# A change to a kernel

A Trainium2 kernel in Tile. Each change is traced through the code before it is run; then its result is given, and at the end why.

## The inputs

From the reference program:

~~~python
kernel_name = 'mk_gnn_preln_d1_gnn_r8_3d1fe4'
_drawn_inputs = setup_inputs
def setup_inputs(seed: int=0):
    np.random.seed(seed)
    _w = jnp.asarray
    def _rec_inputs():
        import jax
        import jax.numpy as jnp
        _gk = jax.random.key(seed)
        x = -0.0002117 + 1 * jax.random.normal(jax.random.fold_in(_gk, 1), (12500, 256), jnp.float32)
        src = jax.random.randint(jax.random.fold_in(_gk, 2), (200000,), 0, 12500, jnp.int32)
        dst = jax.random.randint(jax.random.fold_in(_gk, 3), (200000,), 0, 12500, jnp.int32)
        _o = jnp.argsort(dst, stable=True)
        src = src[_o]
        dst = dst[_o]
        return (x, src, dst)
    x, src, dst = _rec_inputs()
    def _L0_gnn_setup():
        import jax, jax.numpy as jnp
        import numpy as np
        N = 12500
        D = 256
        E = 37500
        BN_EPS = 1e-05
        def _batchnorm(x, gamma, beta):
            mean = jnp.mean(x, axis=0)
            var = jnp.var(x, axis=0)
            return (x - mean) * jax.lax.rsqrt(var + BN_EPS) * gamma + beta
        key = jax.random.key(seed)
        ks = jax.random.split(key, 8)
        h = jax.random.normal(ks[0], (N, D), dtype=jnp.float32)
        edge_index = jax.random.randint(ks[1], (2, E), 0, N, dtype=jnp.int64)
        W1 = jax.random.normal(ks[2], (D, 2 * D), dtype=jnp.float32) / np.sqrt(D)
        b1 = jnp.zeros((2 * D,), dtype=jnp.float32)
        g1 = jnp.ones((2 * D,), dtype=jnp.float32)
        bt1 = jnp.zeros((2 * D,), dtype=jnp.float32)
        W2 = jax.random.normal(ks[3], (2 * D, D), dtype=jnp.float32) / np.sqrt(2 * D)
        b2 = jnp.zeros((D,), dtype=jnp.float32)
        g2 = jnp.ones((D,), dtype=jnp.float32)
        bt2 = jnp.zeros((D,), dtype=jnp.float32)
        eps_gin = jnp.zeros((), dtype=jnp.float32)
        return {'h': h, 'edge_index': edge_index, 'W1': W1, 'b1': b1, 'g1': g1, 'bt1': bt1, 'W2': W2, 'b2': b2, 'g2': g2, 'bt2': bt2, 'eps_gin': eps_gin}
    _L0_gnn_all = _L0_gnn_setup()
    _L0_gnn_in = {k: v for k, v in _L0_gnn_all.items() if k in ('W1', 'b1', 'g1', 'bt1', 'W2', 'b2', 'g2', 'bt2', 'eps_gin')}
    del _L0_gnn_all
    return {'x': x, 'src': src, 'dst': dst, 'L0_gnn_W1': _L0_gnn_in['W1'], 'L0_gnn_b1': _L0_gnn_in['b1'], 'L0_gnn_g1': _L0_gnn_in['g1'], 'L0_gnn_bt1': _L0_gnn_in['bt1'], 'L0_gnn_W2': _L0_gnn_in['W2'], 'L0_gnn_b2': _L0_gnn_in['b2'], 'L0_gnn_g2': _L0_gnn_in['g2'], 'L0_gnn_bt2': _L0_gnn_in['bt2'], 'L0_gnn_eps_gin': _L0_gnn_in['eps_gin']}
def setup_inputs(seed=0):
    import zlib
    import numpy as np
    out = dict(_drawn_inputs(seed))
    spreads = {'L0_gnn_b1': (0.0, 0.8),
     'L0_gnn_g1': (1.0, 0.2),
     'L0_gnn_bt1': (0.0, 0.302),
     'L0_gnn_b2': (0.0, 0.8),
     'L0_gnn_g2': (1.0, 0.2),
     'L0_gnn_bt2': (0.0, 0.1)}
    factors = {}
    for name, (base, spread) in spreads.items():
        noise = np.random.default_rng([zlib.crc32(name.encode()), seed]).standard_normal(out[name].shape)
        drawn = base * np.exp(spread * noise) if base else spread * noise
        out[name] = jnp.asarray(drawn.astype(out[name].dtype))
    for name, factor in factors.items():
        out[name] = (out[name] * factor).astype(out[name].dtype)
    return out
~~~

## The kernel

This version passes the check below. Parts that the changes do not touch are left out, as marked.

~~~python
import collections
import functools
from contextlib import ExitStack
import concourse.bass as bass
import concourse.tile as tile
from concourse import mybir
from concourse._compat import with_exitstack
F32 = mybir.dt.float32
F32R = mybir.dt.float32r
F8 = mybir.dt.float8e4
I32 = mybir.dt.int32
AF = mybir.ActivationFunctionType
OP = mybir.AluOpType
PSUM = bass.MemoryType.PSUM
DRAM = bass.MemoryType.DRAM
P = 128
R = 4
EPS = 1e-5
GT = 10
MARGIN = 64
AHEAD = 4
LEAD = 34
EARLY = 2
FRONT = 2
RING = 3
LOW = 8
HIGH = 4
XIN = 1
SETS = 2
JOINT = 12
WIN = 12
BLK = 8
PACE = 2
RINGS = 10
BUSY = 12500
# ... lines 36 to 44 stand in the diff
CLOSE = 5
@with_exitstack
def kernel_body(
    ctx: ExitStack,
    tc: tile.TileContext,
    x: bass.AP,
    src: bass.AP,
    dst: bass.AP,
    w1: bass.AP,
    b1: bass.AP,
    g1: bass.AP,
    bt1: bass.AP,
    w2: bass.AP,
    b2: bass.AP,
    g2: bass.AP,
    bt2: bass.AP,
    eps_gin: bass.AP,
    out: bass.AP,
):
    nc = tc.nc
    N, D = x.shape
    E = src.shape[0]
    H = w1.shape[1]
    DC = D // P
    HC = H // P
    CH = P * R
    NCH = -(-N // CH)
    assert N % R == 0 and E // P >= LEAD * GT
    chunks = []
    for g in range(NCH):
        rows = min(CH, N - g * CH)
        chunks.append((g * CH, rows // R))
    NTILE = -(-E // P)
    full_tiles = E // P
    left = E - full_tiles * P
    NG = -(-NTILE // GT)
    assert max(LEAD, NCH) < NG - CLOSE
    STEP = -(-N * P * GT // E)
    few = range(LEAD, LEAD + FEW)
    LINE = NG - SETS * JOINT - FEW
    LAST = LINE - CLOSE
    ENTER = [LAST - 1 - JOINT // (2 * PACE)]
    ENTER = [(LEAD * (SETS - 1 - z) + ENTER[0] * (z + 1)) // SETS for z in range(SETS)]
    UNTIL = ENTER[-1]
    ENTER = [e - EASE for e in ENTER]
    zones = [range(ENTER[z] + FEW + z * JOINT, ENTER[z] + FEW + (z + 1) * JOINT) for z in range(SETS)]
    kinds = [*zones, few]
    counted = [i for zone in kinds for i in zone]
    line = [i for i in range(NG) if i not in counted]
    pos = {i: k for k, i in enumerate(line)}
    NT = len(counted) * GT
    ROWS = GT * WIN
    assert ENTER[0] > LEAD + 4 and 2 * FEW * R <= BLK * 2 and FEW <= 2 and GT * WIN <= P and zones[-1][-1] < NG - CLOSE - 2
    WIDE = P + 2 * MARGIN
    NBLK = -(-max(NTILE, NG * GT) // P)
    PU = -(-max(NTILE, NG * GT) // NBLK)
    consts = ctx.enter_context(tc.tile_pool(name="consts", bufs=1))
    dram = ctx.enter_context(tc.tile_pool(name="dram", bufs=1, space=DRAM))
    h_tab = dram.tile([N, 2 * D], F32, name="h_tab")
    h_one = dram.tile([N, D], F32, name="h_one")
    def move(eng, sb, table, g, store):
        n0, w = chunks[g]
        full = w - w % 16
        for p0, p1 in ((0, full), (full, w)):
            if p0 == p1:
                continue
            side = table[n0 + p0 * R : n0 + p1 * R, :].rearrange("(p c) d -> p c d", c=R)
            if store:
                eng.dma_start(side, sb[p0:p1])
            else:
                eng.dma_start(sb[p0:p1], side)
    jp = consts.tile([P, P], I32, name="jp")
    nc.gpsimd.iota(jp, pattern=[[1, P]], base=0, channel_multiplier=-1)
    ident = consts.tile([P, P], F32, name="ident")
    diagonal = nc.vector.tensor_scalar(ident, jp, 0.0, None, op0=OP.is_equal)
    ones = consts.tile([P, 1], F32, name="ones")
    nc.vector.memset(ones, 1.0)
    epst = consts.tile([P, 1], F32, name="epst")
    nc.vector.memset(epst, EPS)
    srcT = consts.tile([P, NBLK * P], I32, name="srcT")
# ... lines 125 to 342 left out
    def fast():
# ... lines 344 to 352 left out
        def carry(eng, sb, table, g, store):
            n0 = chunks[g][0]
            for c0, c1, rows in pieces(g):
# ... lines 356 to 358 left out
                if store:
                    eng.dma_start(side, sb[:rows, c0:c1, :])
                else:
                    eng.dma_start(sb[:rows, c0:c1, :], side)
        with ExitStack() as fs:
# ... lines 364 to 372 left out
            with ExitStack() as es:
# ... lines 374 to 416 left out
                alone = {GAP + 2 + GAP * k: k for k in range(ALONE)}
                assert ALONE <= VN and 2 * GAP > GAP + 2 and GAP * ASK >= P and max(alone) < LEAD - AHEAD - 1
# ... lines 419 to 517 left out
                    rs = sel.tile([P, n], F32, name="rs" + tag, bufs=3)
                    nc.vector.reciprocal(rs, sd)
                    nb = sel.tile([P, n], F32, name="nb" + tag, bufs=3)
                    nc.vector.scalar_tensor_tensor(nb, st[:, :, 1], -1.0, rs, op0=OP.mult, op1=OP.mult)
                    scaled[tag, k] = rs, nb
                def relus(v, rows, to, tag, k):
                    rs, nb = scaled.pop((tag, k))
                    for c in reversed(range(rows)):
                        nc.scalar.activation(
                            slot(to, c), slot(v, c), AF.Relu, bias=nb[:, c : c + 1], scale=rs[:, c : c + 1]
                        )
                def relu_of(t, f):
                    part = t[:, f % DC, :]
                    nc.scalar.activation(part, part, AF.Relu, bias=of1[:, f : f + 1], scale=sc1[:, f : f + 1])
                xts, hts, pcs = {}, {}, {}
                def x_chunk(g):
                    if g >= NCH:
                        return
                    n = chunks[g][1] * R
                    xts[g] = x_places[g % 4]
                    if n < CH:
                        nc.vector.memset(xts[g], 0.0)
                    carry(nc.sync, xts[g], x, g, store=False)
                def look_chunk(g):
                    look(((0, R, xts[g]),), -(-len(parts[g]) // 2), "c", g)
                def h_chunk(g):
                    hts[g] = h_places[g % 3]
                    n = len(parts[g])
                    relus(((0, R, xts.pop(g)),), n, ((0, R, hts[g]),), "c", g)
                    nc.scalar.copy(both_place[:, :n, 0, :].bitcast(F32R), hts[g][:, :n, :])
                    x_chunk(g + 3)
                def h_halves(g):
                    n = len(parts[g])
                    for c in range(n):
                        nc.vector.scalar_tensor_tensor(
                            both_place[:, c, 1, :].bitcast(F32R), hts[g][:, c, :], 1.0, both_place[:, c, 0, :],
                            op0=OP.mult, op1=OP.subtract,
                        )
                    carry(nc.sync, both_place.rearrange("p c k d -> p c (k d)"), h_tab, g, store=True)
                def turn(g):
                    ht = hts.pop(g)
                    pcs[g] = []
                    for d in range(DC):
                        ph = banks["t"].tile([P, CH], F32, name="ph")
                        for c in range(len(parts[g])):
                            nc.tensor.transpose(
                                ph[:, c * P : (c + 1) * P], ht[:, c, d * P : (d + 1) * P], ident
                            )
                        pcs[g].append(ph)
                def turn_out(g):
                    n = chunks[g][1] * R
                    hc = col_places[g % 2]
                    for d, ph in enumerate(pcs.pop(g)):
                        if d % 2:
                            nc.scalar.copy(hc[:, d, :n], ph[:, :n])
                        else:
                            nc.vector.tensor_copy(hc[:, d, :n], ph[:, :n])
                    nc.sync.dma_start(h_cols[g, :, :, :n], hc[:, :, :n])
                numbers = vrows.bitcast(I32)
                starts = [i * GT * P for i in alone]
                nc.sync.dma_start(
                    numbers[:ALONE], bass.AP(tensor=src.tensor, offset=src.offset + starts[0], ap=[[GAP * GT * P, ALONE], [1, P]])
                )
                asked, asked_to = {}, {}
                def rows_apart(s, part):
                    for i, k in alone.items():
                        begin = i - GAP - 2
                        if not begin <= s < begin + GAP:
                            continue
                        a, b = ASK * (s - begin), min(P, ASK * (s - begin + 1))
                        if part == 0:
                            _, values = nc.values_load_multi_w_load_instructions(
                                numbers[k : k + 1, a:b], engines=[mybir.EngineType.SP], min_val=0, max_val=N - 1,
                                skip_runtime_bounds_check_because="src holds row numbers of x",
                            )
                            asked.update(zip(range(a, b), values))
                        middle = (a + b) // 2
                        for p in range(*((a, middle), (middle, b))[part]):
                            row_in = nc.sync.dma_start(
                                pair_places[k % 2][p : p + 1, 0, :], x[bass.ds(asked.pop(p), 1), :]
# ... lines 598 to 605 stand in the diff
                inside = tc.alloc_semaphore("inside")
                uses, arrival = [0] * len(landing), {}
                def place_of(i):
                    return i % (AHEAD + 1) if i < LEAD else AHEAD + 1 + pos[i] % RING
                def gather(i):
                    t0, n = groups[i]
                    k = i % (AHEAD + 1)
                    if i >= LEAD:
                        pair = rows_pool.tile([P, 2 * GT, D], F32, name="gt")
                        ga = ((0, GT, pair.rearrange("p (t k) d -> p t (k d)", k=2)),)
                    elif k < EARLY:
                        ga = early[k]
                    else:
                        ga = ((0, GT, singles[k - EARLY]),)
                    if i in alone:
                        ga = ((0, 2, pair_places[alone[i] % 2]), (2, ga[0][1], ga[0][2][:, 2:, :]), *ga[1:])
                    for t in reversed(range(t0, t0 + n)):
                        if i in alone and t == t0:
                            continue
                        rows = left if t == full_tiles else P
                        fetch = nc.gpsimd.indirect_dma_start(
                            out=slot(ga, t - t0)[:rows], out_offset=None, in_=x if i < LEAD else h_tab,
                            in_offset=bass.IndirectOffsetOnAxis(ap=srcT[:rows, t : t + 1], axis=0),
                        )
                        if i < NG - 2:
                            tc.no_tile_sem_insts.add(fetch.ins.name)
                            tc.add_to_no_dep_group(f"rows{i}", fetch.ins)
                            fetch.then_inc(inside if t > t0 + (i in alone) else landing[place_of(i)], 16)
                    if i < NG - 2:
                        uses[place_of(i)] += 1
                        arrival[i] = landing[place_of(i)], 16 * uses[place_of(i)]
                    gathered[i] = ga
                def wait_for(i, eng):
# ... lines 639 to 645 stand in the diff
                    tc.declare_fence(reader.ins, group=f"rows{i}")
                def span(i):
                    return STEP * i - MARGIN, STEP * i - MARGIN + WIDE
                def width(i):
                    return min(WIDE, N - span(i)[0])
                def reach(i):
                    lo, hi = span(i)
                    return range(max(lo, 0) // CH, -(-min(hi, N) // CH))
                zc, ohs, summed, zss, ats, placed, slices = {}, {}, {}, {}, {}, {}, {}
                def z_load(c):
                    n = chunks[c][1] * R
                    zc[c] = zcp.tile([P, DC, CH], F32, name="zc")
                    nc.sync.dma_start(zc[c][:, :, :n], h_cols[c, :, :, :n])
                def z_scale(c):
                    n = chunks[c][1] * R
                    nc.scalar.activation(zc[c][:, :, :n], zc[c][:, :, :n], AF.Copy, scale=gin1)
                def edges(i):
                    t0, n = groups[i]
                    ohs[i] = sel.tile([P, GT, P], F32, name="oh", bufs=FRONT + 1)
                    oh = ohs[i][:, :n, :]
                    nc.vector.tensor_tensor(
                        oh.bitcast(F32R) if i >= LEAD else oh,
                        col[:, :P].unsqueeze(1).to_broadcast([P, n, P]),
                        dstT[:, t0 : t0 + n].unsqueeze(2).to_broadcast([P, n, P]),
                        op=OP.is_equal,
                    )
                def sum_place(i):
                    if i >= LEAD:
                        return banks["s"].tile([P, 2, D], F32, name="ps")
                    return half_sums[:, i % 2, :]
                def sums(i, among=()):
                    t0, n = groups[i]
                    ga, oh = gathered.pop(i), ohs.pop(i)
                    waited = wait_for(i, nc.tensor)
                    ps = sum_place(i)
                    order = list(reversed(range(n)))
                    at = {(k + 1) * n // (len(among) + 1): work for k, work in enumerate(among)}
                    for k, j in enumerate(order):
                        if k in at:
                            at[k]()
                        rows = left if t0 + j == full_tiles else P
                        lhsT, rhs, to = oh[:rows, j, :], slot(ga, j)[:rows], ps
                        if i >= LEAD:
                            lhsT, rhs, to = lhsT.bitcast(F32R), rhs.bitcast(F32R), ps.rearrange("p k d -> p (k d)")
                        reader = nc.tensor.matmul(to, lhsT=lhsT, rhs=rhs, start=(j == order[0]), stop=(j == order[-1]))
                        if waited:
                            behind(i, reader)
                            waited = False
                    summed[i] = ps
                def edges_at(i):
                    t0, n = groups[i]
                    w = width(i)
                    off = sel.tile([P, 1], F32, name="off")
                    nc.vector.tensor_sub(off, shift[:, i : i + 1], row)
                    to = sel.tile([P, GT], F32, name="to")
                    nc.vector.tensor_scalar(to[:, :n], dstT[:, t0 : t0 + n], off, None, op0=OP.add)
                    ohs[i] = []
                    per = GT * P // w
                    for k in range(0, n, per):
                        m = min(per, n - k)
                        oh = sel.tile([P, GT, P], F32, name="oh", bufs=FRONT + 1)
                        oh = oh.rearrange("p t c -> p (t c)")[:, : m * w].rearrange("p (t c) -> p t c", c=w)
                        nc.vector.tensor_tensor(
                            oh.bitcast(F32R),
                            col[:, :w].unsqueeze(1).to_broadcast([P, m, w]),
                            to[:, k : k + m].unsqueeze(2).to_broadcast([P, m, w]),
                            op=OP.is_equal,
                        )
                        ohs[i] += [oh[:, j, :] for j in range(m)]
                def sums_at(i, among=()):
                    t0, n = groups[i]
                    ga, oh, w = gathered.pop(i), ohs.pop(i), width(i)
                    if i < NG - 1:
                        pz = [banks["s"].tile([P, 2, D], F32, name="ps")[:, 0, :] for _ in range(DC)]
                    else:
                        pz = [banks["z"].tile([P, DC, WIDE], F32, name="pz2")[:, 0, :] for _ in range(DC)]
                    at = {k * n // (len(among) + 1): work for k, work in enumerate(among, 1)}
                    for j in reversed(range(n)):
                        if n - 1 - j in at:
                            at[n - 1 - j]()
# ... lines 726 to 812 left out
                def keep_t(c, f, ph, copy, eng):
# ... lines 814 to 816 left out
                    eng.dma_start(t_tab[c, :, f, :n], ts[:, :n])
# ... lines 818 to 1316 left out
            def by_four(eng, sb, table, g, store):
                if len(parts[g]) < R:
                    carry(eng, sb, table, g, store)
                    return
                side = table[chunks[g][0] : chunks[g][0] + CH, :].rearrange("(p c) d -> p c d", c=R)
                if store:
                    eng.dma_start(side, sb)
                else:
                    eng.dma_start(sb, side)
            fs.enter_context(tc.manual_schedule())
            with tc.tile_pool(name="ps_y", bufs=2, space=PSUM, reuse_waits="tile") as ps_y:
# ... lines 1328 to 1351 left out
                def h_load(eng, g):
                    eng.dma_start(yT[g], h_cols[g, :, :, : chunks[g][1] * R])
                def x_load(eng, g, place):
                    xrs[g] = place
                    by_four(eng, place, x, g, store=False)
# ... lines 1357 to 1498 left out
                def relu_out(y, d, eng=nc.scalar):
                    sc, of = sc2[:, d : d + 1], of2[:, d : d + 1]
                    if eng is nc.vector:
                        eng.tensor_scalar(y[:, d, :], y[:, d, :], sc, of, op0=OP.mult, op1=OP.add)
                    else:
                        eng.activation(y[:, d, :], y[:, d, :], AF.Relu, bias=of, scale=sc)
# ... lines 1505 to 1783 left out
~~~

## The check

Each version is built for the chip and then run in the instruction-level simulator with its race detector on. The run must end, and the outputs must be finite and agree with the reference within bounds. A version can fail by a data race, a semaphore race, a deadlock, NaN or inf, wrong values, a read of memory that it has not written, or a refusal by the build. The simulator fills memory that was never written with NaN and refuses most reads of bytes that still belong to an earlier tile. Tile gives a tile its slot at its first write; tiles of one tag take their slots in the order in which the code first writes them, while other ready work may be reordered; a deadlock over slots is found when the kernel is built.

## Change 1, to the kernel above

~~~diff
--- before.py
+++ after.py
@@ -36,9 +36,9 @@
 AWAY = 3
 EASE = 3
 FEW = 2
-GAP = 5
-ALONE = 5
-ASK = 26
+GAP = 6
+ALONE = 4
+ASK = 22
 COPIES = 2
 GROUP = 4
 GAHEAD = 3
@@ -598,8 +598,8 @@
                             )
                             tc.no_tile_sem_insts.add(row_in.ins.name)
                             tc.add_to_no_dep_group(f"rows{i}", row_in.ins)
-                            row_in.then_inc(apart_sem, 16)
-                apart_sem = tc.alloc_semaphore("apart")
+                            row_in.then_inc(apart_sem[k % 2], 16)
+                apart_sem = [tc.alloc_semaphore(f"apart{k}") for k in range(2)]
                 groups = [(t0, min(GT, NTILE - t0)) for t0 in range(0, NTILE, GT)]
                 gathered = {i: early[i] for i in range(EARLY)}
                 landing = [tc.alloc_semaphore(f"whole{k}") for k in range(AHEAD + 1 + RING)]
@@ -639,7 +639,7 @@
                     if i in arrival:
                         eng.wait_ge(*arrival.pop(i))
                         if i in alone:
-                            eng.wait_ge(apart_sem, 16 * P * (alone[i] + 1))
+                            eng.wait_ge(apart_sem[alone[i] % 2], 16 * P * (alone[i] // 2 + 1))
                         return True
                 def behind(i, reader):
                     tc.declare_no_dep(reader.ins, group=f"rows{i}", reason="its engine waits for the group's semaphore")
~~~

### Trace

1. Diff inventory.
 - Constants: `GAP` 5→6, `ALONE` 5→4, `ASK` 26→22. These reach `alone`, its assert, `starts`, the load into `numbers`, the windows of `rows_apart`, and the choice of ring place in `gather`.
 - `rows_apart`: `row_in` now increments `apart_sem[k % 2]`.
 - Allocation: a list of two semaphores replaces one.
 - `wait_for`: waits on `apart_sem[alone[i] % 2]` for `16 * P * (alone[i] // 2 + 1)`.
 - No tile, tag or shape is added.

2. Map and assert. `alone` was {7,12,17,22,27} and becomes {8:0, 14:1, 20:2, 26:3}. `ALONE <= VN` passed with 5, so 4 holds. 12 > 8 holds. `GAP * ASK` = 132 >= 128 holds. max 26 < 34 - 4 - 1 = 29 holds. The build passes this line.

3. Are the right row numbers loaded? `starts[0]` = 8·10·128 = 10240, with step `GAP * GT * P` = 7680: 10240, 17920, 25600, 33280. These are 8, 14, 20 and 26 times 1280, each the first tile of its group. The last read ends at 33408 < 200000. Row k of `numbers` matches `alone[i]`.

4. Are all 128 partitions written? `begin` is 0, 6, 12, 18. At offsets 0..5 the ranges are 0-22, 22-44, 44-66, 66-88, 88-110, 110-128. Part 0 of the last trip takes 110..119 and part 1 takes 119..128, so `asked` empties. Windows [0,6), [6,12), [12,18), [18,24) do not overlap. The last used s is 23, where it was 24, so a caller that covered the old steps covers these. The callers are in left-out lines. A load now fills 22 registers, fewer than 26.

5. Semaphore values. Each k adds 128·16 = 2048.
 - sem 0: k=0 reaches 2048 and group 8 waits for 2048; k=2 reaches 4096 and group 20 waits for 4096.
 - sem 1: k=1, group 14, 2048; k=3, group 26, 4096.
 In `rows_apart`, `k` is the loop variable of `alone.items()`; the comprehension's `k` is its own. No wait exceeds its total.

6. Can k=2's increments meet group 8's wait? The Trainium skill (DMA page) warns that two DMAs in flight on one semaphore can fill each other's count. Rows of k=2 write `pair_places[0][p, 0]`, which group 8's matmul reads. They belong to group `rows20`, while the reader's dependency is waived only for `rows8`, so SP still waits for that matmul. It stands behind PE's wait of 2048. Hence increments of k=2 start after the wait is met. k=1, which may be in flight, counts on the other semaphore. The same argument closes k=3 against group 14.

7. Could SP's wait hang? k=2 rows begin at s=12 and need group 8; k=3 begin at s=18 and need group 14. The distance is four steps where it was three (10 against 7). Group 8's own rows end at s=5. No cycle appears.

8. Ring place. Formerly 7, 12, 17, 22, 27 all had i % 5 = 2, always `singles[0]`. Now 8→3 (`singles[1]`), 14→4 (`singles[2]`), 20→0 (`early[0]`), 26→1 (`early[1]`). Does the rewritten `ga` suit `early`? It becomes pair slots 0-1, the first piece from 2 through `[:, 2:, :]`, then `*ga[1:]`. That keeps further pieces. It needs a first piece of at least two slots; the definition of `early` is left out, so this stays open.

9. Skipped slots. Group 8 leaves slots 0 and 1 of `singles[1]` alone, and group 13 writes them. Their last reader is group 3, a tracked dependency. Could group 13's landing increment, from slot 0, precede group 8's wait? Its fetches run slots 9 down to 0 on the Pool queue. Slots 9..2 wait for group 8's matmuls, which follow its landing wait. The slot 0 fetch is written behind them on that queue, so its increment comes later. Place 3 counts 16, 32, 48 for groups 3, 8, 13. Group 8's slot 1 fetch gives the 32, since `t > t0 + 1` is false there.

10. Data in slot 1 of the pair: group 20's fetch overwrites what group 8 read, again across different groups, so the dependency stays. Slot 0 is complete before the matmuls by the second `wait_ge`. The remaining groups 7, 12, 17, 22, 27 gather all ten tiles from `x`, since `i in alone` is false.

11. Weighing. No printed line gives a wrong count, an unwritten row or a cycle. The riskiest new access is `ga[0][2][:, 2:, :]` on `early[0]` and `early[1]`, which `*ga[1:]` accommodates as far as printed. The riskiest order is SP rewriting `pair_places[0]` at s=12, closed by group 8's reader being outside `rows20`. A pass is forecast.

Verdict before the run: it passes the check (chance of passing: 84 in 100).

### Result

The version passed the check. It also gave the right result on a Trainium2 chip.

## Why change 1 passed

A near version failed with a semaphore race:

~~~text
SemaphoreRace: DVE (I-1810) waits for semaphore $100 apart >= 2048, which can be met by SP (I-645) (incremented it to 16), SP (I-646) (incremented it to 32), SP (I-647) (incremented it to 48), SP (I-648) (incremented it to 64), SP (I-649) (incremented it to 80), SP (I-650) (incremented it to 96), SP (I-651) (incremented it to 112), SP (I-652) (incremented it to 128), SP (I-653) (incremented it to 144), SP (I-654) (incremented it to 160), SP (I-655) (incremented it to 176), SP (I-709) (incremented it to 192), SP (I-710) (incremented it to 208), SP (I-711) (incremented it to 224), SP (I-712) (incremented it to 240), SP (I-713) (incremented it to 256), SP (I-714) (incremented it to 272), SP (I- [cut]
~~~

From that version to this one:

~~~diff
--- before.py
+++ after.py
@@ -599,6 +599,6 @@
                             tc.no_tile_sem_insts.add(row_in.ins.name)
                             tc.add_to_no_dep_group(f"rows{i}", row_in.ins)
-                            row_in.then_inc(apart_sem, 16)
-                apart_sem = tc.alloc_semaphore("apart")
+                            row_in.then_inc(apart_sem[k % 2], 16)
+                apart_sem = [tc.alloc_semaphore(f"apart{k}") for k in range(2)]
                 groups = [(t0, min(GT, NTILE - t0)) for t0 in range(0, NTILE, GT)]
                 gathered = {i: early[i] for i in range(EARLY)}
@@ -640,5 +640,5 @@
                         eng.wait_ge(*arrival.pop(i))
                         if i in alone:
-                            eng.wait_ge(apart_sem, 16 * P * (alone[i] + 1))
+                            eng.wait_ge(apart_sem[alone[i] % 2], 16 * P * (alone[i] // 2 + 1))
                         return True
                 def behind(i, reader):
~~~

The delicate place is group 8's wait. With `GAP = 6`, its rows (k=0) are requested at s=0..5 and group 14's rows (k=1) from s=6. The two sets write different `pair_places`, so the buffers put no order between k=1's DMAs and group 8's reader.

In the near version both sets incremented one `apart`. Its message names a DVE wait for `apart >= 2048`, which is group 8's value, 16·128·1, and SP increments that can meet it. The list is cut before it reaches 2048, but the repair takes only the rows of k=1 and k=3 off this semaphore, and the race is gone.

`row_in.then_inc(apart_sem[k % 2], 16)` sends k=1 to the other semaphore. The next user of semaphore 0 is k=2, which writes the place that group 8 reads. Only `rows8` is waived for that reader, so the k=2 rows, in group `rows20`, stay ordered behind it. The rule comes from the message, and the Trainium skill's DMA page agrees: two DMAs in flight on one semaphore can fill each other's count.

The older kernel also used one semaphore and passed with `GAP = 5`. The printed lines do not show what ordered its k=1 rows behind group 7's wait or behind the increments that this wait counted.

The trace in hindsight. The forecast was right. Step 6 decided it: k=1 "counts on the other semaphore", and k=2 is held by reuse of the pair place. Step 6 is false where it says the reader "stands behind PE's wait of 2048" and is a matmul. The near run shows DVE waiting for that 2048, and `arrival.pop(i)` lets only one engine take the wait, so group 8's first waiting reader is on DVE. The ordering argument survives the swap. Steps 9 and 10 lean on the same "matmuls". Steps 4 and 8 rested on left-out lines, the callers and the shape of `early`; the pass settles both for the simulator, and the chip's result was right. The counts 2048 and 4096, the windows and the ring places recount correctly.

To carry over. When DMAs for successive groups alternate between buffers and signal by cumulative counts, check that each later set sharing a semaphore is ordered behind the earlier wait or behind the increments that this wait counts. One semaphore per buffer lets the buffer's own reuse dependency supply that order.
